# A change to a kernel

A Trainium2 kernel in raw Bass. Each change is traced through the code before it is run; then its result is given, and at the end why.

## The inputs

From the reference program:

~~~python
kernel_name = 'mk_conv_preact_d4_conv_nchw8_r4_8d78a8'
~~~

The reference program's inputs, by name, type and shape:

~~~text
x: float32 [4, 8, 256, 256]
L0_conv_weight: float32 [8, 8, 3, 3]
L0_conv_bias: float32 [8]
L1_conv_weight: float32 [8, 8, 3, 3]
L1_conv_bias: float32 [8]
L2_conv_w1: float32 [8, 256, 1024]
L2_conv_b1: float32 [8, 1024]
L2_conv_w2: float32 [8, 1024, 256]
L2_conv_b2: float32 [8, 256]
L3_conv_weight: float32 [8, 8, 3, 3]
L3_conv_bias: float32 [8]
~~~

## The kernel

This version passes the check below. Parts that the changes do not touch are left out, as marked.

~~~python
from contextlib import ExitStack
import concourse.bass as bass
from concourse import mybir
ALU = mybir.AluOpType
ACT = mybir.ActivationFunctionType
F32 = mybir.dt.float32
F16 = mybir.dt.float16
U32 = mybir.dt.uint32
ds = bass.ds
P = 128
NB, NC, NH, NW = 4, 8, 256, 256
R = 8
W2 = 2
HALF_P = NC * R
NT = NH // R
NJ = NW // W2
IMG = NT * NJ
CH = 512
NCH = IMG // CH
TC = CH // NJ
NPR = NCH // 2
QUAD = 4
NQ = NCH // QUAD
PITCH = NJ + 2
GROUP = 2 * R * W2
EPS = 1e-5
NE, NF = 8, 1024
LAST = NE - 2
ENDING = ((LAST, 0, LAST), (LAST + 1, 0, LAST + 1), (LAST, 1, LAST + 2), (LAST + 1, 1, LAST + 3))
FT = NF // P
DH = W2
NPAIR = NB // 2
TT = 2 * NT
XS, WS, HS = 64.0, 256.0, 16.0
HK = 48
KH = HK + 1
ABOVE, BELOW, THIRD, DEAL = 0, 1, 2, 3
SIDE, EDGE, CWN = P, P + HALF_P, P + 2 * HALF_P
RING = 5
G_RING = 4
G2_BANK, TR_BANK, STAT_BANK = 4, 6, 5
L3_STAT_BANK = (2, 6)
LAST_OUT = ((4, 5), (1, 2))
# ... lines 44 to 47 left out
HCH = CH // 2
WARM_UP = 8
WARM_TILES = 16
THIRDS_BY_ACT = ((10, 0), (10, 1), (11, 0), (11, 1))
RSTD_STEPS = 3
HALO_HALF = 128
X0_CUTS = (0, 3, 5, 7, 8)
PRODUCTS = ((0, 0), (1, 0), (0, 1))
def pieces(g):
    if g == 0:
        return [(0, 1), (1, 1), (2, 2), (4, 1), (5, 1), (6, 2)]
    return [(0, 2), (2, 2), (4, 1), (5, 1), (6, 2)]
PIECES = [(g, i, n) for g in range(12) for i, n in pieces(g)]
PIECE_OF = {(g, i + k): m for m, (g, i, n) in enumerate(PIECES) for k in range(n)}
FIRST_PIECE = {g: PIECE_OF[g, 0] for g in range(12)}
FULL_BY_DVE, LOW_BY_DVE = PIECE_OF[0, 2], PIECE_OF[0, QUAD]
ORDER = [("c", g, i) for g in range(8) for i in range(NCH)]
# ... lines 65 to 70 left out
X_NEW_AT = {k: n + 1 for n, k in enumerate(ORDER)}
PREPARED = {(6, 0, 1): (0, 1), (6, QUAD, 0): (2, 3), (6, QUAD, 1): (4, 5),
            (7, 0, 0): (6, 7), (7, 0, 1): (8, 9), (7, QUAD, 0): (10, 11),
            (7, QUAD, 1): (14, 15)}
IN_LAST_TILES = (12, 13)
POOL_LOW = (3, 5, 7, 9, 11, 13)
EARLY_SUMS = 6
HI_BY_ACT = (1, 3, 5, 6, 7)
def low_by_dve(m):
    return m - sum(k < m for k in POOL_LOW)
def stat_of_step(g):
    return g if g < 8 else g + 4
def image_of_step(g):
    return g % 4
SLOTS = 3
SLOT = [g % SLOTS for g in range(8)] + [g % SLOTS for g in range(4)]
HAD = [max((f for f in range(g) if SLOT[f] == SLOT[g]), default=None) for g in range(12)]
USES = [SLOT[:g].count(SLOT[g]) for g in range(12)]
def bass_program(nc, x, consts, ones, cw, w1, w2, out):
    ctx = ExitStack()
    def at(name, offset, shape, dt):
        return nc.alloc_sbuf_tensor_at(name, shape, dt, offset=offset)
    def sem(name):
        return nc.alloc_semaphore(name)
    base = (nc.sbuf_base + 31) // 32 * 32
    X_OFF = base
    XY_OFF = X_OFF + NB * IMG * 4
    XN_OFF = XY_OFF + NB * IMG * 4
    XN_SLOT = 2 * NT * PITCH * 2
    HALO_OFF = XN_OFF + 2 * XN_SLOT
    CW_OFF = HALO_OFF + 2 * XN_SLOT
    SCR_OFF = CW_OFF + 3 * 2 * CWN * 2
    C_OFF = SCR_OFF + 2 * 2 * CH * 4
    X = at("X", X_OFF, [P, NB * IMG], F32)
    XT = at("XT", XY_OFF, [P, NPAIR, TT, DH, NC, 2, R], F16)
    YT = at("YT", XY_OFF, [P, NPAIR, TT, DH, NC, R], F32)
    XN = [at(f"XN{s}", XN_OFF + s * XN_SLOT, [P, 2, NT, PITCH], F16) for s in range(2)]
    HALO = [at(f"HALO{s}", HALO_OFF + s * XN_SLOT, [P, 2, NT, PITCH], F16) for s in range(2)]
    THIRD_OFF = XY_OFF + 3 * IMG * 4 - 2 * XN_SLOT
    XN.append(at("XN2", THIRD_OFF, [P, 2, NT, PITCH], F16))
    HALO.append(at("HALO2", THIRD_OFF + XN_SLOT, [P, 2, NT, PITCH], F16))
    HID = [at(f"HID{p}", XN_OFF + p * XN_SLOT, [P, 2, FT, CH], F16) for p in range(NPAIR)]
    W1F = at("W1F", HALO_OFF, [P, DH * NF], F32)
    W1S = at("W1S", HALO_OFF + DH * NF * 4, [P, 2, DH * NF], F16)
    W2F = at("W2F", HALO_OFF + XN_SLOT, [P, FT * NW], F32)
    W2S = at("W2S", HALO_OFF + XN_SLOT + FT * NW * 4, [P, 2, FT * NW], F16)
    PRE = at("PRE", XY_OFF + 3 * IMG * 4, [P, NCH, CH], F32)
    PRE3 = at("PRE3", XN_OFF + XN_SLOT, [P, NCH, CH], F32)
    CWF = at("CWF", XY_OFF, [P, 3, CWN], F32)
    CWT = at("CWT", CW_OFF, [P, 2, 3, CWN], F16)
    SCR = at("SCR", SCR_OFF, [P, 2, 2 * CH], F32)
    o = C_OFF
    CONST = at("CONST", o, [P, 2 * P + (FT + DH) * NE], F32); o += (2 * P + (FT + DH) * NE) * 4
    ST = at("ST", o, [P, 4, NCH, 6], F32); o += 4 * NCH * 6 * 4
    MV = at("MV", o, [P, 16, 2], F32); o += 16 * 2 * 4
    SM = at("SM", o, [P, 16, 5], F32); o += 16 * 5 * 4
    SC = at("SC", o, [P, 16, 2], F32); o += 16 * 2 * 4
    RS = at("RS", o, [P, 8], F32); o += 32
    assert o <= nc.sbuf_usable_end, (o, nc.sbuf_usable_end)
    IDF, GRP, BT = CONST[:, 0:P], CONST[:, P:2 * P], CONST[:, 2 * P:]
    HALF = RS[:, 2:3]
    PS = nc.alloc_psum_tensor("PS", [P, 8 * CH], F32)
    def bank(k, p0=0, p1=P):
        if isinstance(k, int):
            return PS[p0:p1, k * CH:(k + 1) * CH]
        return PS[p0:p1, ds(k * CH, CH)]
    def conv_bank(q):
        return q % RING if q < 8 * NCH else L3_BANKS[q - 8 * NCH]
    def stat_psum(n, col):
        k = 0 if n == 13 else L3_STAT_BANK[n - 14] if n > 13 else STAT_BANK
        return PS[:, k * CH + col:k * CH + col + 1]
    def pre(m):
        return PRE[:, m % NCH] if m < 3 * NCH else PRE3[:, m % NCH]
    def xt_part(m, part):
        b, j = m // NCH, m % NCH
        tt = (b % 2) * NT + j * TC
        return XT[:, b // 2, tt:tt + TC, :, :, part, :].rearrange("p t h c r -> p (t h c) r")
    def tr_bank(m):
        return bank(TR_BANK + m % 2).rearrange("p (k r) -> p k r", r=R)
    def yt_part(e, p, dh):
        if isinstance(e, int):
            return YT[:, p, :, dh, e, :]
        return YT[:, p, :, dh, ds(e, 1), :].rearrange("p t e r -> p t (e r)")
    def x_chunk(b, i, n=1):
        return X[:, b * IMG + i * CH:b * IMG + (i + n) * CH]
# ... lines 156 to 185 left out
    pre_mm = sem("pre_mm")
    xt_hi = sem("xt_hi")
    xt_lo = sem("xt_lo")
    xt_whole, xt_lo_pool = sem("xt_whole"), sem("xt_lo_pool")
    w1_hi, w1_ok = sem("w1_hi"), sem("w1_ok")
    w1_first = sem("w1_first")
# ... lines 192 to 199 left out
    def shifted_rows(queue, s, rows, src_rows, by, t0, nt, shift, signal):
        run = (nt - 1) * PITCH + NJ
        src = XN[s][src_rows].rearrange("p k t j -> p k (t j)")
        n = src.shape[0]
        dst = HALO[s][rows:rows + DEAL * (n - 1) + 1:DEAL].rearrange("p k t j -> p k (t j)")
        f = (t0 + by) * PITCH + 1 + shift
        queue.dma_start(dst[:, :, t0 * PITCH:t0 * PITCH + run], src[:, :, f:f + run]
                        ).then_inc(signal, 16)
    def neighbours(t0, t1):
        return ((0, R - 1, -1, max(t0, 1), t1), (1, 0, 1, t0, min(t1, NT - 1)))
    def halo_columns(queue, s, t0, t1, signal, which=(0, 1)):
        for below, row, by, u0, u1 in [neighbours(t0, t1)[k] for k in which]:
            for half in range(2):
                shifted_rows(queue, s, half * HALF_P + (BELOW if below else ABOVE),
                             slice(row, P, R), by, u0, u1 - u0, 0, signal)
    def halo_thirds(queue, s, t0, t1, signal, which=(0, 1)):
        for below, row, by, u0, u1 in [neighbours(t0, t1)[k] for k in which]:
            for half in range(2):
                w = 1 - half
                shifted_rows(queue, s, half * HALF_P + THIRD + DEAL * NC * below,
                             slice(w * HALF_P + row, (w + 1) * HALF_P, R),
                             by, u0, u1 - u0, -1 if w == 1 else 1, signal)
    block = ctx.enter_context(nc.Block())
    @block.sync
    def _(sp):
        def load_image(b, t0, t1, signal):
            sp.dma_start(X[:, b * IMG + t0 * NJ:b * IMG + t1 * NJ], x[b][:, t0 * NJ:t1 * NJ]
                         ).then_inc(signal, 16)
# ... lines 228 to 251 left out
        def load_ones(s):
            rows = HALO[s][HK:HK + HALF_P + 1:HALF_P, 0].rearrange("p t j -> p (t j)")
            sp.wait_ge(zero_ok[s], 4)
            sp.dma_start(rows, ones).then_inc(ones_in[s], 16)
        def load_w1(e):
            if e > 0:
                sp.wait_ge(w1_ok, e)
            sp.dma_start(W1F[:], w1[e if e < NE else e - 2]).then_inc(w1_in, 16)
        def load_w2(e):
            if e > 0:
                sp.wait_ge(w2_ok, e)
            sp.dma_start(W2F[:], w2[e if e < NE else e - 2]).then_inc(w2_in, 16)
# ... lines 264 to 286 left out
        def store(b, i, n=2):
            sp.wait_ge(x_new, X_NEW_AT["c", 8 + b, i + n - 1])
            sp.dma_start(out[b][:, i * CH:(i + n) * CH], x_chunk(b, i, n)).then_inc(out_done, 16)
        def store_half(b, i):
            store(b, i)
            store(b, i + 2)
# ... lines 293 to 302 left out
        halos(11)
        store(NB - 1, 0)
        store(NB - 1, 4, 1)
        store(NB - 1, 6, 1)
        sp.wait_ge(out_done, 16 * (NPR * NB + 2))
    @block.gpsimd
    def _(pool):
        def zero_halo(s, nth):
            for k, p0 in enumerate((0, HALF_P)):
                pool.memset(HALO[s][p0:p0 + HK, :, 0:NT:NT - 1], 0.0).then_inc(zero_ok[s], 1)
                pool.wait_ge(zero_ok[s], 2 * nth + k + 1)
        def zero_pads(s, nth):
            pool.memset(XN[s][:, :, :, 0:PITCH:PITCH - 1], 0.0).then_inc(pads_ok[s], 1)
            pool.wait_ge(pads_ok[s], nth + 1)
        def scale_and_bias(n):
            pool.wait_ge(var_ok, 2 * (n + 1))
            r0, t = RS[:, 0:1], RS[:, 1:2]
            pool.tensor_tensor(r0, SM[:, n, 2:3], HALF, ALU.pow).then_inc(rstd_ok, 1)
            pool.wait_ge(rstd_ok, RSTD_STEPS * n + 1)
            pool.tensor_scalar(t, r0, r0, SM[:, n, 4:5], ALU.mult, ALU.mult).then_inc(rstd_ok, 1)
            pool.wait_ge(rstd_ok, RSTD_STEPS * n + 2)
            pool.tensor_scalar(SC[:, n, 0:1], t, 1.5 * XS, r0, ALU.add, ALU.mult
                               ).then_inc(rstd_ok, 1)
            pool.wait_ge(rstd_ok, RSTD_STEPS * n + 3)
            pool.tensor_tensor(SC[:, n, 1:2], SM[:, n, 3:4], SC[:, n, 0:1], ALU.mult
                               ).then_inc(norm_ok, 1)
# ... lines 329 to 343 left out
        def low_parts(g, first=0, last=None):
            for k in range(len(pieces(g)))[first:last]:
                if FIRST_PIECE[g] + k != LOW_BY_DVE:
                    low_part(FIRST_PIECE[g] + k)
        def pre_chunk(m):
            b, j = m // NCH, m % NCH
            if NCH <= m < 3 * NCH:
                pool.wait_ge(pre_mm, m - NCH + 1)
            if m == 3 * NCH:
                pool.wait_ge(conv_mm, 2 * NCH * 8)
            pool.wait_ge(norm_ok, 8 + b + 1)
            pool.tensor_scalar(pre(m), x_chunk(b, j), SC[:, 8 + b, 0:1], SC[:, 8 + b, 1:2],
                               ALU.mult, ALU.add).then_inc(pre_ok, 1)
# ... lines 357 to 381 left out
        low_parts(7, 3)
        def xt_low(m):
            k = POOL_LOW.index(m)
            pool.wait_ge(xt_whole, k + 1)
            pool.wait_ge(xt_hi, m + 1)
            pool.tensor_tensor(xt_part(m, 1), SCR[:, k % 2, 0:CH], xt_part(m, 0), ALU.subtract
                               ).then_inc(xt_lo_pool, 1)
        for j in range(2, NCH):
            pre_chunk(j)
        scale_and_bias(9)
        for j in range(0, NCH, 2):
            xt_low(3 + j)
            pre_chunk(NCH + j)
            pre_chunk(NCH + j + 1)
        scale_and_bias(10)
        xt_low(11)
        xt_low(13)
        for j in range(NCH):
            pre_chunk(2 * NCH + j)
# ... lines 401 to 424 left out
    def _(act):
# ... lines 426 to 446 left out
            act.activation(SCR[:, m % 2, 0:n * CH], src, ACT.Identity,
                           bias=SC[:, k, 1:2], scale=SC[:, k, 0:1]
                           ).then_inc(xn_ok, 2 if m == FULL_BY_DVE + 1 else 1)
        def slot_free(g):
            act.wait_ge(norm_ok, stat_of_step(g) + 1)
            if HAD[g] is not None:
                s, f = SLOT[g], HAD[g]
                act.wait_ge(conv_mm, 2 * NCH * (f + 1))
                act.wait_ge(halo_a[s], HALO_HALF * USES[g])
                act.wait_ge(halo_b[s], HALO_HALF * USES[g])
            if g == 8:
                act.wait_ge(hid_ok, NE * NPAIR * FT)
            if g == 8:
                act.wait_ge(g2_mm, 4 * (NE - 1) + 2)
            if g == 9:
                act.wait_ge(g2_mm, 4 * NE + 2)
            if g == 10:
                act.wait_ge(ty_mm, 3 * NCH)
        def normalise(g):
            slot_free(g)
            for k in range(len(pieces(g))):
                normalise_piece(FIRST_PIECE[g] + k)
        def xt_high(m):
            act.wait_ge(pre_mm, m + 1)
            act.copy(xt_part(m, 0), tr_bank(m)).then_inc(xt_hi, 1)
            if m in POOL_LOW:
                k = POOL_LOW.index(m)
                if k == 0:
                    act.wait_ge(lo_ok, FIRST_PIECE[8])
                elif k >= 2:
                    act.wait_ge(xt_lo_pool, k - 1)
                act.copy(SCR[:, k % 2, 0:CH], bank(TR_BANK + m % 2)).then_inc(xt_whole, 1)
        def split_high(src, dst, landed, made, e):
            act.wait_ge(landed, 16 * e + 16)
            act.activation(dst[:, 0], src[:], ACT.Copy, scale=WS).then_inc(made, 1)
        def gelu(e, ft, a):
            act.wait_ge(g1_mm, a + 1)
            act.activation(SCR[:, ft % 2, 0:CH], bank(ft % G_RING), ACT.Gelu,
                           bias=BT[:, ds(e * FT + ft, 1)], scale=1.0 / (XS * WS)
                           ).then_inc(gelu_ok, 1)
        def first_hidden():
            for ft in range(FT):
                if ft == 0:
                    act.wait_ge(xt_lo_pool, len(POOL_LOW))
                elif ft >= 2:
                    act.wait_ge(hid_ok, ft - 1)
                gelu(0, ft, ft)
                if ft in HI_BY_ACT:
                    act.wait_ge(gelu_ok, ft + 1)
                    act.activation(HID[0][:, 0, ft], SCR[:, ft % 2, 0:CH], ACT.Copy, scale=HS
                                   ).then_inc(first_hi, 1)
                if ft == 1:
                    split_high(W2F, W2S, w2_in, w2_hi, 0)
        def hidden(e, p):
            for ft in range(FT):
                act.wait_ge(hid_ok, e * 16 + p * FT + (ft - 1))
                gelu(e, ft, e * 16 + p * FT + ft)
        def next_w1(e):
            act.wait_ge(g1_mm, e * 16)
            split_high(W1F, W1S, w1_in, w1_hi, e)
        def result(e, p, dh):
            act.wait_ge(g2_mm, e * 4 + (p * DH + dh + 1))
            act.activation(
                yt_part(e, p, dh),
                bank(G2_BANK + dh).rearrange("p (t r) -> p t r", r=R),
                ACT.Identity, bias=BT[:, ds(e * DH + (NE * FT + dh), 1)],
                scale=1.0 / (HS * WS)).then_inc(yt_ok, 1)
        def results(e):
            for p in range(NPAIR):
                for dh in range(DH):
                    result(e, p, dh)
        act.wait_ge(cw_in, 16)
        act.activation(CWT[:, 0], CWF[:], ACT.Copy, scale=WS).then_inc(cw_hi, 1)
        act.activation(SCR[:, 1, 0:3 * CWN], CWF[:].rearrange("p l k -> p (l k)"), ACT.Copy,
                       scale=WS).then_inc(cw_whole, 1)
        act.wait_ge(cst_in, 16)
        slot_free(0)
        for k in range(6):
            normalise_piece(k)
        for g in range(1, 8):
            normalise(g)
        for m in range(2 * NCH):
            xt_high(m)
            if m == NCH + 1:
                split_high(W1F, W1S, w1_in, w1_hi, 0)
        first_hidden()
        for m in range(2 * NCH, NB * NCH):
            xt_high(m)
            if m == 3 * NCH:
                result(0, 0, 0)
        result(0, 0, 1)
        hidden(0, 1)
        next_w1(1)
        result(0, 1, 0)
        result(0, 1, 1)
        def expert(e):
            act.wait_ge(g2_mm, e * 4)
            split_high(W2F, W2S, w2_in, w2_hi, e)
            with act.Fori(0, NPAIR) as p:
                hidden(e, p)
        with act.Fori(1, LAST) as e:
            expert(e)
            next_w1(e + 1)
            results(e)
        def ending_hidden(k):
            e, p, load = ENDING[k]
            act.wait_ge(g2_mm, 4 * LAST + 2 * k)
            split_high(W2F, W2S, w2_in, w2_hi, load)
            for ft in range(FT):
                a = 16 * LAST + FT * k + ft
                act.wait_ge(hid_ok, a - 1)
                gelu(e, ft, a)
                if p == 1:
                    act.wait_ge(gelu_ok, a + 1)
                    act.activation(HID[k % 2][:, 0, ft], SCR[:, ft % 2, 0:CH], ACT.Copy, scale=HS
                                   ).then_inc(hid_hi, 1)
            if k + 1 < len(ENDING):
                act.wait_ge(g1_mm, 16 * LAST + FT * (k + 1))
                split_high(W1F, W1S, w1_in, w1_hi, load + 1)
        def ending_result(k, dh):
            e, p, _ = ENDING[k]
            act.wait_ge(g2_mm, 4 * LAST + 2 * k + dh + 1)
            act.activation(
                yt_part(e, p, dh),
                bank(G2_BANK + dh).rearrange("p (t r) -> p t r", r=R),
                ACT.Identity, bias=BT[:, e * DH + NE * FT + dh:e * DH + NE * FT + dh + 1],
                scale=1.0 / (HS * WS)).then_inc(yt_ok, 1)
        def last_result(im, dh):
            e, p, _ = ENDING[3]
            act.wait_ge(g2_mm, 4 * NE - 2 + 2 * im + dh + 1)
            act.activation(
                YT[:, p, im * NT:(im + 1) * NT, dh, e, :],
                bank(LAST_OUT[im][dh])[:, 0:HCH].rearrange(
                    "p (t r) -> p t r", r=R),
                ACT.Identity, bias=BT[:, e * DH + NE * FT + dh:e * DH + NE * FT + dh + 1],
                scale=1.0 / (HS * WS)).then_inc(yt_ok, 1)
        for k in range(len(ENDING) - 1):
            ending_hidden(k)
            for dh in range(DH):
                ending_result(k, dh)
        ending_hidden(3)
# ... lines 588 to 592 left out
        for k in range(2, 5):
            normalise_piece(FIRST_PIECE[8] + k)
        for dh in range(DH):
            last_result(1, dh)
        def store(b, i, n=2):
            act.wait_ge(x_new, X_NEW_AT["c", 8 + b, i + n - 1])
            act.dma_start(out[b][:, i * CH:(i + n) * CH], x_chunk(b, i, n)
                          ).then_inc(out_done, 16)
        def last_thirds(g, half):
            s = SLOT[g]
            act.wait_ge(pads_ok[s], 2)
            act.wait_ge(zero_ok[s], 4)
            act.wait_ge(conv_mm, 2 * NCH * (HAD[g] + 1))
            act.wait_ge(lo_ok, PIECE_OF[g, NCH - 1 if half else QUAD] + 1)
            halo_thirds(act, s, half * NT // 2, (half + 1) * NT // 2, (halo_a, halo_b)[half][s])
# ... lines 608 to 613 left out
        store(2, 6)
        store(NB - 1, 2)
        store(NB - 1, 5, 1)
        store(NB - 1, 7, 1)
    @block.vector
    def _(dve):
        bn_count = [0]
        def stats_chunk(n, src, slot):
            dve.bn_stats(ST[:, n % 4, slot], src).then_inc(bn_ok, 1)
            bn_count[0] += 1
        def aggregate(n):
            dve.wait_ge(bn_ok, bn_count[0])
            dve.bn_aggr(MV[:, n], ST[:, n % 4].rearrange("p c s -> p (c s)")
                        ).then_inc(mv_ok, 1)
        def deviation(n):
            dve.wait_ge(mean_mm, n + 1)
            mean = stat_psum(n, 0)
            dve.tensor_tensor(SM[:, n, 0:1], MV[:, n, 0:1], mean, ALU.subtract
                              ).then_inc(dev_ok, 1)
            dve.tensor_scalar(SM[:, n, 3:4], mean, -1.0, None, ALU.mult).then_inc(dev_ok, 1)
            dve.wait_ge(dev_ok, 2 * n + 2)
            dve.scalar_tensor_tensor(out=SM[:, n, 1:2], in0=SM[:, n, 0:1],
                                     scalar=SM[:, n, 0:1], in1=MV[:, n, 1:2],
                                     op0=ALU.mult, op1=ALU.add).then_inc(spread_ok, 1)
        def variance(n):
            dve.wait_ge(var_mm, n + 1)
            dve.tensor_scalar(SM[:, n, 2:3], stat_psum(n, 1), EPS, None, ALU.add
                              ).then_inc(var_ok, 1)
            dve.tensor_scalar(SM[:, n, 4:5], stat_psum(n, 1), EPS, -0.5 * XS, ALU.add, ALU.mult
                              ).then_inc(var_ok, 1)
        def input_stats(b, i):
            if b == 0:
                if i in X0_CUTS:
                    dve.wait_ge(x0_in[X0_CUTS.index(i)], 16)
            elif b == 1:
                dve.wait_ge(x1_in[i // 4], 16)
            else:
                dve.wait_ge(x2_in if b == 2 else x3_in, 16)
            stats_chunk(b, x_chunk(b, i), i)
        def conv_update(g, i):
            q, xc = NCH * g + i, x_chunk(image_of_step(g), i)
            dve.wait_ge(conv_mm, 4 * (q // 2 + 1))
            dve.scalar_tensor_tensor(out=xc, in0=bank(conv_bank(q)), scalar=1.0 / (XS * WS),
                                     in1=xc, op0=ALU.mult, op1=ALU.add).then_inc(x_new, 1)
        def conv_stats(g, i):
            dve.wait_ge(x_new, X_NEW_AT["c", g, i])
            stats_chunk(4 + g, x_chunk(image_of_step(g), i), i)
        def xt_low(m):
            if m in POOL_LOW:
                return
            dve.wait_ge(xt_hi, m + 1)
            dve.tensor_tensor(xt_part(m, 1), tr_bank(m), xt_part(m, 0), ALU.subtract
                              ).then_inc(xt_lo, 1)
        def mlp_chunk(b, i):
            m = NCH * b + i
            xc = x_chunk(b, i)
            dve.wait_ge(ty_mm, m + 1)
            dve.tensor_tensor(xc, bank(TR_BANK + m % 2), xc, ALU.add).then_inc(x_new, 1)
            dve.wait_ge(x_new, X_NEW_AT["y", b, i])
            stats_chunk(12 + b, xc, i)
        def split_low(src, dst, landed, high, made, e):
            dve.wait_ge(landed, 16 * e + 16)
            dve.wait_ge(high, e + 1)
            dve.scalar_tensor_tensor(out=dst[:, 1], in0=src[:], scalar=WS, in1=dst[:, 0],
                                     op0=ALU.mult, op1=ALU.subtract).then_inc(made, 1)
# ... lines 679 to 681 left out
        deviation(0)
        variance(0)
        for i in range(NCH):
            input_stats(1, i)
        aggregate(1)
        def first_whole():
            g, i, n = PIECES[FULL_BY_DVE]
            dve.wait_ge(norm_ok, 1)
            dve.wait_ge(lo_ok, FULL_BY_DVE - 1)
            dve.tensor_scalar(SCR[:, FULL_BY_DVE % 2, 0:n * CH], x_chunk(0, i, n), SC[:, 0, 0:1],
                              SC[:, 0, 1:2], ALU.mult, ALU.add).then_inc(first_full, 1)
        def first_low():
            g, i, n = PIECES[LOW_BY_DVE]
            rows = slice(i * TC, (i + n) * TC)
            dve.wait_ge(hi_ok, LOW_BY_DVE + 1)
            dve.wait_ge(xn_ok, LOW_BY_DVE + 1)
            dve.tensor_tensor(XN[0][:, 1, rows, 1:NJ + 1],
                              SCR[:, LOW_BY_DVE % 2, 0:n * CH].rearrange("p (t j) -> p t j", j=NJ),
                              XN[0][:, 0, rows, 1:NJ + 1], ALU.subtract).then_inc(first_lo, 1)
        first_whole()
        deviation(1)
        first_low()
        variance(1)
        for i in range(NCH):
            input_stats(2, i)
        aggregate(2)
        for i in range(NCH):
# ... lines 709 to 711 left out
            if i == 4:
                variance(2)
        aggregate(3)
        def updates(g, i, n):
            for k in range(n):
                conv_update(g, i + k)
        def stats(g, i, n):
            for k in range(n):
                conv_stats(g, i + k)
        for g in range(EARLY_SUMS):
            for i in range(0, NCH, QUAD):
                updates(g, i, QUAD)
                if i > 0:
                    variance(3 + g)
                stats(g, i, QUAD)
                if i == 0:
                    deviation(3 + g)
            aggregate(4 + g)
        updates(6, 0, QUAD)
        xt_low(0)
        xt_low(1)
        deviation(9)
        stats(6, 0, 2)
        variance(9)
        stats(6, 2, 2)
        xt_low(2)
        updates(6, QUAD, QUAD)
        xt_low(4)
        stats(6, QUAD, QUAD)
        aggregate(10)
        xt_low(6)
        updates(7, 0, QUAD)
        xt_low(8)
        deviation(10)
        stats(7, 0, 2)
        variance(10)
        def first_w1(half, made):
            cols = slice(half * NF // 2, (half + 1) * NF // 2)
            whole = W1F.rearrange("p (h f) -> p h f", h=DH)[:, :, cols]
            high, low = (W1S[:, k].rearrange("p (h f) -> p h f", h=DH)[:, :, cols]
                         for k in range(2))
            dve.wait_ge(w1_in, 16)
            dve.wait_ge(w1_hi, 1)
            dve.scalar_tensor_tensor(out=low, in0=whole, scalar=WS, in1=high, op0=ALU.mult,
                                     op1=ALU.subtract).then_inc(made, 1)
        first_w1(0, w1_first)
        xt_low(10)
        stats(7, 2, 1)
        xt_low(12)
        updates(7, QUAD, 2)
        xt_low(14)
        xt_low(15)
        updates(7, QUAD + 2, 2)
        first_w1(1, w1_ok)
        stats(7, 3, 1)
        def hidden(e, p, extra=None, first=False):
            if not first:
                dve.wait_ge(g2_mm, e * 4 + (2 * p - 2))
            for ft in range(FT):
                a = e * 16 + (p * FT + ft)
                if first and p == 0 and ft in HI_BY_ACT:
                    dve.wait_ge(first_hi, HI_BY_ACT.index(ft) + 1)
                else:
                    dve.wait_ge(gelu_ok, a + 1)
                    dve.tensor_scalar(HID[p][:, 0, ft], SCR[:, ft % 2, 0:CH], HS, None, ALU.mult
                                      ).then_inc(hid_hi, 1)
                    if first and p == 0:
                        dve.wait_ge(hid_hi, ft + 1 - sum(k < ft for k in HI_BY_ACT))
                    else:
                        dve.wait_ge(hid_hi, a + 1 - len(HI_BY_ACT))
                dve.scalar_tensor_tensor(out=HID[p][:, 1, ft], in0=SCR[:, ft % 2, 0:CH],
                                         scalar=HS, in1=HID[p][:, 0, ft], op0=ALU.mult,
                                         op1=ALU.subtract).then_inc(hid_ok, 1)
                if extra is not None:
                    extra(ft)
        def next_w1(e):
            split_low(W1F, W1S, w1_in, w1_hi, w1_ok, e)
        def w2_parts(e):
            split_low(W2F, W2S, w2_in, w2_hi, w2_ok, e)
        def in_first(ft):
            if ft == 1:
                conv_stats(7, QUAD)
                w2_parts(0)
            if ft in (3, 4, 5):
                conv_stats(7, QUAD + ft - 2)
            if ft == 5:
                aggregate(11)
            if ft >= 5:
                xt_low(2 * NCH + ft - 5)
            if ft == 6:
                deviation(11)
            if ft == 7:
                variance(11)
        hidden(0, 0, in_first, first=True)
        for m in range(2 * NCH + 3, NB * NCH):
            xt_low(m)
        dve.wait_ge(pre_mm, NB * NCH)
        hidden(0, 1, first=True)
        next_w1(1)
        with dve.Fori(1, LAST) as e:
            w2_parts(e)
            for p in range(NPAIR):
                hidden(e, p)
            next_w1(e + 1)
        def ending_hidden(k, extra=None):
            e, p, load = ENDING[k]
            dve.wait_ge(g2_mm, 4 * LAST + 2 * k - 2)
            for ft in range(FT):
                a = 16 * LAST + FT * k + ft
                if p == 0:
                    dve.wait_ge(gelu_ok, a + 1)
                    dve.tensor_scalar(HID[k % 2][:, 0, ft], SCR[:, ft % 2, 0:CH], HS, None,
                                      ALU.mult).then_inc(hid_hi, 1)
                dve.wait_ge(hid_hi, a + 1 - len(HI_BY_ACT))
                dve.scalar_tensor_tensor(out=HID[k % 2][:, 1, ft], in0=SCR[:, ft % 2, 0:CH],
                                         scalar=HS, in1=HID[k % 2][:, 0, ft], op0=ALU.mult,
                                         op1=ALU.subtract).then_inc(hid_ok, 1)
                if extra is not None:
                    extra(ft)
            if k + 1 < len(ENDING):
                next_w1(load + 1)
        def in_third(ft):
            if ft in (4, 7):
                mlp_chunk(0, (4, 7).index(ft))
        def in_fourth(ft):
            if ft == 2:
                mlp_chunk(1, 2)
                variance(12)
            if ft in (4, 6):
                mlp_chunk(1, ft // 2 + 1)
        w2_parts(LAST)
        ending_hidden(0)
        w2_parts(LAST + 1)
        ending_hidden(1)
        w2_parts(LAST + 2)
        ending_hidden(2, in_third)
        for i in range(2, NCH):
            mlp_chunk(0, i)
        aggregate(12)
        mlp_chunk(1, 0)
        mlp_chunk(1, 1)
        deviation(12)
        w2_parts(LAST + 3)
        ending_hidden(3, in_fourth)
        for i in range(5, NCH):
            mlp_chunk(1, i)
        aggregate(13)
        deviation(13)
        mlp_chunk(2, 0)
        variance(13)
        for i in range(1, NCH):
            mlp_chunk(2, i)
        aggregate(14)
        mlp_chunk(3, 0)
        def last_updates(g, i, n):
            for k in range(QUAD):
                conv_update(g, i + k)
                if n is not None and k == 0:
                    deviation(n)
                if n is not None and k == 1:
                    variance(n)
        last_updates(8, 0, 14)
        mlp_chunk(3, 1)
# ... lines 875 to 884 left out
        conv_update(9, 3)
        variance(15)
        last_updates(9, QUAD, None)
        for g in range(10, 12):
# ... lines 889 to 891 left out
    def _(pe):
        def group_mean(n):
            pe.wait_ge(mv_ok, n + 1)
            if n == 12:
                pe.wait_ge(yt_ok, 4 * NE - 2)
            elif n == 13:
                pe.wait_ge(gelu_ok, NE * NPAIR * FT)
            elif n == 14:
                pe.wait_ge(yt_ok, 4 * NE + 2)
            elif n == 15:
                pe.wait_ge(x_new, X_NEW_AT["y", 3, 6])
            elif n >= 1:
                pe.wait_ge(var_ok, 2 * n)
            pe.matmul(stat_psum(n, 0), GRP, MV[:, n, 0:1], start=True, stop=True
                      ).then_inc(mean_mm, 1)
        def group_variance(n):
            pe.wait_ge(spread_ok, n + 1)
            pe.matmul(stat_psum(n, 1), GRP, SM[:, n, 1:2], start=True, stop=True
                      ).then_inc(var_mm, 1)
        def centre(g, i):
# ... lines 912 to 930 left out
            to, rows = bank(conv_bank(q)), slice(i * TC, (i + 1) * TC)
            for n, (part, w) in enumerate(((0, 0), (0, 1), (1, 0))):
                if n == 0:
                    pe.wait_ge(hi_ok, PIECE_OF[g, i] + 1)
                if n == 2 and (g, i) == (0, QUAD):
                    pe.wait_ge(first_lo, 1)
                elif n == 2:
                    pe.wait_ge(lo_ok, PIECE_OF[g, i] + 1)
                pe.matmul(to, CWT[:, w, l, 0:P], XN[s][:, part, rows, 1:NJ + 1],
                          start=(n == 0), stop=False)
        def sides(g, i, part, w, signal=None):
            s, l, k = SLOT[g], g // 4, conv_bank(NCH * g + i)
            rows, last = slice(i * TC, (i + 1) * TC), signal is conv_mm
            odd = pe.matmul(bank(k, HALF_P, P), CWT[0:HALF_P, w, l, SIDE:EDGE],
                            XN[s][0:HALF_P, part, rows, 2:NJ + 2], start=False, stop=last)
            even = pe.matmul(bank(k, 0, HALF_P), CWT[HALF_P:P, w, l, SIDE:EDGE],
                             XN[s][HALF_P:P, part, rows, 0:NJ], start=False, stop=last)
            if signal is not None:
                even.then_inc(signal, 1)
                odd.then_inc(signal, 1)
        def halo(g, i, part, w, signal=None):
            s, l, k = SLOT[g], g // 4, conv_bank(NCH * g + i)
            rows, last = slice(i * TC, (i + 1) * TC), signal is conv_mm
            kh = KH if part == 0 else HK
            even = pe.matmul(bank(k, 0, HALF_P), CWT[0:kh, w, l, EDGE:CWN],
                             HALO[s][0:kh, part, rows, 0:NJ], start=False, stop=last)
            odd = pe.matmul(bank(k, HALF_P, P), CWT[HALF_P:HALF_P + kh, w, l, EDGE:CWN],
                            HALO[s][HALF_P:HALF_P + kh, part, rows, 0:NJ],
                            start=False, stop=last)
            if signal is not None:
                even.then_inc(signal, 1)
                odd.then_inc(signal, 1)
        def tiles(g, i0, between=None):
            arrived = halo_a if i0 == 0 else halo_b
            pe.wait_ge(arrived[SLOT[g]], HALO_HALF * (USES[g] + 1))
            crossed = 2 * (NCH * g + i0)
            for a, b, signal in ((0, 1, cross_mm), (2, 3, cross_mm),
                                 (1, 0, conv_mm), (3, 2, conv_mm)):
                if (a, b) == (1, 0) and between is not None:
                    between()
                if signal is conv_mm:
                    crossed += 4
                    pe.wait_ge(cross_mm, crossed)
                for n, (part, w) in enumerate(PRODUCTS):
                    sides(g, i0 + a, part, w, signal if n == 2 else None)
                    halo(g, i0 + b, part, w, signal if n == 2 else None)
        def before_step(g):
            if g == 0:
                pe.wait_ge(cw_ok, 1)
            pe.wait_ge(pads_ok[SLOT[g]], 1 if g < 8 else 2)
            pe.wait_ge(zero_ok[SLOT[g]], 2 if g < 8 else 4)
            pe.wait_ge(ones_in[SLOT[g]], 16 if g < 8 else 32)
        def pre_transposes(m):
            pe.wait_ge(pre_ok, m + 1)
            if m - 2 in POOL_LOW:
                pe.wait_ge(xt_whole, POOL_LOW.index(m - 2) + 1)
            elif m >= 2:
                pe.wait_ge(xt_lo, low_by_dve(m - 1))
            to = bank(TR_BANK + m % 2)
            for t in range(TC):
                mm = pe.transpose(to[:, t * P:(t + 1) * P],
                                  pre(m)[:, t * NJ:(t + 1) * NJ], IDF)
            mm.then_inc(pre_mm, 1)
        def result_transposes(b, i):
            m = NCH * b + i
            if m < 2:
                pe.wait_ge(xt_lo, low_by_dve(NB * NCH))
                pe.wait_ge(yt_ok, 4 * NE - 4)
            else:
                pe.wait_ge(x_new, X_NEW_AT["y", (m - 2) // NCH, (m - 2) % NCH])
            if b >= 2:
                pe.wait_ge(yt_ok, 4 * NE + 2 * (b - 2))
            to = bank(TR_BANK + m % 2)
            for t in range(TC):
                tt = (b % 2) * NT + i * TC + t
                mm = pe.transpose(to[:, t * NJ:(t + 1) * NJ],
                                  YT[:, b // 2, tt].rearrange("p h c r -> p (h c r)"), IDF)
            mm.then_inc(ty_mm, 1)
        def first_product(ft, h, part, w, start=False, stop=False):
            return pe.matmul(bank(ft % G_RING),
                             W1S[:, w, h * NF + ft * P:h * NF + (ft + 1) * P],
                             XT[:, 0, :, h, 0, part, :], start=start, stop=stop)
        def first_tile(ft):
            if ft == 0:
                pe.wait_ge(w1_first, 1)
                pe.wait_ge(xt_hi, 2 * NCH)
            if ft == FT // 2:
                pe.wait_ge(w1_ok, 1)
            for h in range(DH):
                for w in range(2):
                    first_product(ft, h, 0, w, start=(h == 0 and w == 0))
            if ft == 0:
                return
            if ft == 1:
                pe.wait_ge(xt_lo, low_by_dve(2 * NCH))
                pe.wait_ge(xt_lo_pool, len(POOL_LOW))
            for t in ((0, 1) if ft == 1 else (ft,)):
                for h in range(DH):
                    mm = first_product(t, h, 1, 0, stop=(h == DH - 1))
                mm.then_inc(g1_mm, 1)
        def hidden(e, p, between=None, part_of_end=None):
            for ft in range(FT):
                if part_of_end is None:
                    a, load = e * 16 + (p * FT + ft), e
                else:
                    a, load = 16 * LAST + FT * part_of_end + ft, ENDING[part_of_end][2]
                if isinstance(e, int) and a < G_RING:
                    pe.wait_ge(x_new, X_NEW_AT["c", 7, NCH - G_RING + a])
                else:
                    pe.wait_ge(gelu_ok, a - (G_RING - 1))
                if isinstance(e, int) and e == 0 and p == 0:
                    first_tile(ft)
                    continue
                if ft == 0:
                    pe.wait_ge(w1_ok, load + 1)
                    if isinstance(e, int) and e == 0:
                        pe.wait_ge(xt_lo, low_by_dve(2 * NCH * (p + 1)))
                        pe.wait_ge(xt_lo_pool, len(POOL_LOW))
                n = 0
                for h in range(DH):
                    for part, w in ((0, 0), (1, 0), (0, 1)):
                        if isinstance(e, int):
                            rhs = XT[:, p, :, h, e, part, :]
                        else:
                            rhs = XT[:, p, :, h, ds(e, 1), part, :].rearrange(
                                "p t e r -> p t (e r)")
                        mm = pe.matmul(
                            bank(ft % G_RING),
                            W1S[:, w, h * NF + ft * P:h * NF + (ft + 1) * P],
                            rhs, start=(n == 0), stop=(n == 3 * DH - 1))
                        n += 1
                mm.then_inc(g1_mm, 1)
                if between is not None:
                    between(ft)
        def output(e, p, h, between=None, part_of_end=None):
            k = p * DH + h
            if part_of_end is None:
                done, ready, load, slot = e * 4 + k, e * 16 + p * FT, e, p
            else:
                done, ready = 4 * LAST + 2 * part_of_end + h, 16 * LAST + FT * part_of_end
                load, slot = ENDING[part_of_end][2], part_of_end % 2
            if isinstance(e, int) and 4 * e + k == 0:
                pe.wait_ge(x_new, X_NEW_AT["c", 7, NCH - 1])
            elif isinstance(e, int) and 4 * e + k == 1:
                pe.wait_ge(var_ok, 2 * 12)
            else:
                pe.wait_ge(yt_ok, done - 1)
            for ft in range(FT):
                if h == 0:
                    pe.wait_ge(hid_ok, ready + (ft + 1))
                if ft == 0 and h == 0:
                    pe.wait_ge(w2_ok, load + 1)
                for part, w in ((0, 0), (1, 0), (0, 1)):
                    mm = pe.matmul(bank(G2_BANK + h),
                                   W2S[:, w, ft * NW + h * P:ft * NW + (h + 1) * P],
                                   HID[slot][:, part, ft],
                                   start=(ft == 0 and part == 0 and w == 0),
                                   stop=(ft == FT - 1 and w == 1))
                if between is not None:
                    if ft == FT - 1:
                        mm.then_inc(g2_mm, 1)
                    between(ft)
            if between is None:
                mm.then_inc(g2_mm, 1)
        def last_output(im, h):
            done, ready = 4 * NE - 2 + h, NE * NPAIR * FT - FT
            if im == 0:
                pe.wait_ge(yt_ok, done - 1)
            if im == 0 and h == 1:
                pe.wait_ge(var_ok, 2 * 13)
            if im == 1:
                pe.wait_ge(gelu_ok, NE * NPAIR * FT)
            half = slice(im * HCH, (im + 1) * HCH)
            for ft in range(FT):
                if im == 0 and h == 0:
                    pe.wait_ge(hid_ok, ready + ft + 1)
                if im == 0 and h == 0 and ft == 0:
                    pe.wait_ge(w2_ok, ENDING[3][2] + 1)
                for part, w in PRODUCTS:
                    mm = pe.matmul(bank(LAST_OUT[im][h])[:, 0:HCH],
                                   W2S[:, w, ft * NW + h * P:ft * NW + (h + 1) * P],
                                   HID[1][:, part, ft, half],
                                   start=(ft == 0 and part == 0 and w == 0),
                                   stop=(ft == FT - 1 and w == 1))
                if ft == FT - 1:
                    mm.then_inc(g2_mm, 1)
                in_last_output(im, h, ft)
        def expert(e):
            for p in range(NPAIR):
                hidden(e, p)
            for p in range(NPAIR):
                for h in range(DH):
                    output(e, p, h)
        pe.wait_ge(cst_in, 16)
        group_mean(0)
        group_variance(0)
        for _ in range(WARM_UP):
            pe.matmul(PS[:, 0:P], GRP, IDF, start=True, stop=True)
        def keep_warm(n):
            for _ in range(n):
                pe.matmul(bank(TR_BANK), CWT[:, 0, 0, 0:P], XN[0][:, 0, 0:TC, 1:NJ + 1],
                          start=True, stop=True)
        def in_last_tiles():
            for m in IN_LAST_TILES:
                pre_transposes(m)
        before_step(0)
        centre(0, 0)
        keep_warm(2)
        centre(0, 1)
        keep_warm(3)
        group_mean(1)
        keep_warm(4)
        group_variance(1)
        keep_warm(2)
        centre(0, 2)
        centre(0, 3)
        centre(0, 4)
        keep_warm(WARM_TILES)
        group_mean(2)
        keep_warm(WARM_TILES // 4)
        group_variance(2)
        tiles(0, 0)
        for i in range(QUAD + 1, NCH):
            centre(0, i)
        group_mean(3)
        tiles(0, QUAD)
        group_variance(3)
        for g in range(1, 8):
            before_step(g)
            for i in range(0, NCH, QUAD):
                for k in range(QUAD):
                    centre(g, i + k)
                    if i > 0 and k == 2 and g >= EARLY_SUMS:
                        group_variance(3 + g)
                if i > 0 and g < EARLY_SUMS:
                    group_mean(3 + g)
                for m in PREPARED.get((g, i, 0), ()):
                    pre_transposes(m)
                tiles(g, i, in_last_tiles if (g, i) == (7, QUAD) else None)
                if i > 0 and g < EARLY_SUMS:
                    group_variance(3 + g)
                if i == 0 and g >= EARLY_SUMS:
                    group_mean(3 + g)
                for m in PREPARED.get((g, i, 1), ()):
                    pre_transposes(m)
        TRANSPOSED_AT = (0, 1, 3, 4, 5, 6, 7, 8, 9, 10, 11, 12, 13, 14, 15, 15)
        def in_first_output(ft):
            place = h * FT + ft
            if place == 2:
                group_mean(11)
            if place == 5:
                group_variance(11)
            for k, at_place in enumerate(TRANSPOSED_AT):
                if at_place == place:
                    pre_transposes(2 * NCH + k)
        hidden(0, 0)
        for h in range(DH):
            output(0, 0, h, in_first_output)
        hidden(0, 1)
        for h in range(DH):
            output(0, 1, h)
        with pe.Fori(1, LAST) as e:
            expert(e)
        def in_third_hidden(ft):
            if ft in (4, 7):
                result_transposes(0, (4, 7).index(ft))
        def in_third_output(ft):
            places = (1, 3, 7, 9, 11, 13, 14, 15)
            if h * FT + ft in places:
                m = 2 + places.index(h * FT + ft)
                result_transposes(m // NCH, m % NCH)
        def in_fourth_hidden(ft):
            if ft == 0:
                group_mean(12)
            if ft in (2, 4, 6):
                result_transposes(1, 1 + ft // 2)
            if ft == 2:
                group_variance(12)
        def in_last_output(im, h, ft):
            at_place = (im, h, ft)
            if (im, h) == (0, 0) and ft in (1, 3, 5):
                result_transposes(1, 5 + ft // 2)
            if at_place == (1, 0, 2):
                group_mean(13)
            if at_place == (1, 0, 7):
                group_variance(13)
            if at_place in LAST_PLACES:
                result_transposes(2, LAST_PLACES.index(at_place))
        LAST_PLACES = ((1, 0, 5), (1, 0, 7), (1, 1, 2), (1, 1, 6))
        between = ((None, None), (None, None), (in_third_hidden, in_third_output))
        for k, (e, p, _) in enumerate(ENDING[:3]):
            hidden(e, p, between[k][0], k)
            for h in range(DH):
                output(e, p, h, between[k][1], k)
        hidden(NE - 1, 1, in_fourth_hidden, 3)
        for im in range(2):
            for h in range(DH):
                last_output(im, h)
        def results(b, first, last):
            for i in range(first, last + 1):
                result_transposes(b, i)
        def last_centres(g, first, last):
            for i in range(first, last + 1):
                centre(g, i)
        results(2, 4, 5)
        before_step(8)
        last_centres(8, 0, 1)
        results(2, 6, 6)
# ... lines 1239 to 1265 left out
CONVS = ("L0", "L1", "L3")
# ... lines 1267 to 1293 left out
def kernel(**inputs):
    import concourse.bacc as bacc
    import numpy as np
    from concourse.bass_utils import run_bass_kernel_spmd
    nc = bacc.Bacc("TRN2", target_bir_lowering=False, num_devices=1)
    given = {name: np.asarray(a) for name, a in inputs.items()}
    arrays = {}
    tiled = given["x"].reshape(NB, NC, NT, R, NJ, W2)
    arrays["x"] = tiled.transpose(0, 5, 1, 3, 2, 4).reshape(NB, P, IMG)
    same = np.arange(P) % HALF_P // (2 * R)
    group = np.where(same[:, None] == same[None, :], np.float32(1.0 / GROUP), np.float32(0.0))
    b1 = given["L2_conv_b1"].reshape(NE * FT, P).transpose(1, 0)
    b2 = given["L2_conv_b2"].reshape(NE, NJ, DH).transpose(1, 0, 2).reshape(P, NE * DH)
    arrays["consts"] = np.concatenate([np.eye(P, dtype=np.float32), group, b1, b2], 1)
    arrays["conv_bands"] = conv_bands(np, [given[f"{l}_conv_weight"] for l in CONVS],
                                      [given[f"{l}_conv_bias"] for l in CONVS])
    arrays["ones"] = np.full((W2, NT * PITCH), XS, np.float16)
    arrays["w1"] = given["L2_conv_w1"].reshape(NE, P, DH * NF)
    w2 = given["L2_conv_w2"].reshape(NE, FT, P, NJ, DH)
    arrays["w2"] = w2.transpose(0, 2, 1, 4, 3).reshape(NE, P, FT * NW)
    arrays = {name: np.ascontiguousarray(a) for name, a in arrays.items()}
    t = {name: nc.dram_tensor(name, a.shape, F16 if name == "ones" else F32,
                              kind="ExternalInput").ap() for name, a in arrays.items()}
    out = nc.dram_tensor("out", (NB, P, IMG), F32, kind="ExternalOutput").ap()
    bass_program(nc, t["x"], t["consts"], t["ones"], t["conv_bands"], t["w1"], t["w2"], out)
    y = np.asarray(run_bass_kernel_spmd(nc, [arrays], core_ids=[0]).results[0]["out"])
    y = y.reshape(NB, W2, NC, R, NT, NJ).transpose(0, 2, 4, 3, 5, 1)
    return np.ascontiguousarray(y.reshape(NB, NC, NH, NW))
~~~

## The check

Each version is built for the chip and then run in the instruction-level simulator with its race detector on. The run must end, and the outputs must be finite and agree with the reference within bounds. A version can fail by a data race, a semaphore race, a deadlock, NaN or inf, wrong values, a read of memory that it has not written, or a refusal by the build. The simulator fills memory that was never written with NaN and refuses most reads of bytes that still belong to an earlier tile.

## Change 1, to the kernel above

~~~diff
--- before.py
+++ after.py
@@ -497,6 +497,8 @@
                                    ).then_inc(first_hi, 1)
                 if ft == 1:
                     split_high(W2F, W2S, w2_in, w2_hi, 0)
+                if ft >= FT - 2:
+                    xt_high(2 * NCH + ft - (FT - 2))
         def hidden(e, p):
             for ft in range(FT):
                 act.wait_ge(hid_ok, e * 16 + p * FT + (ft - 1))
@@ -530,7 +532,7 @@
             if m == NCH + 1:
                 split_high(W1F, W1S, w1_in, w1_hi, 0)
         first_hidden()
-        for m in range(2 * NCH, NB * NCH):
+        for m in range(2 * NCH + 2, NB * NCH):
             xt_high(m)
             if m == 3 * NCH:
                 result(0, 0, 0)
@@ -800,10 +802,10 @@
                 xt_low(2 * NCH + ft - 5)
             if ft == 6:
                 deviation(11)
-            if ft == 7:
-                variance(11)
         hidden(0, 0, in_first, first=True)
-        for m in range(2 * NCH + 3, NB * NCH):
+        xt_low(2 * NCH + 3)
+        variance(11)
+        for m in range(2 * NCH + 4, NB * NCH):
             xt_low(m)
         dve.wait_ge(pre_mm, NB * NCH)
         hidden(0, 1, first=True)
@@ -1006,27 +1008,27 @@
                 mm = pe.transpose(to[:, t * NJ:(t + 1) * NJ],
                                   YT[:, b // 2, tt].rearrange("p h c r -> p (h c r)"), IDF)
             mm.then_inc(ty_mm, 1)
-        def first_product(ft, h, part, w, start=False, stop=False):
+        def first_product(p, ft, h, part, w, start=False, stop=False):
             return pe.matmul(bank(ft % G_RING),
                              W1S[:, w, h * NF + ft * P:h * NF + (ft + 1) * P],
-                             XT[:, 0, :, h, 0, part, :], start=start, stop=stop)
-        def first_tile(ft):
+                             XT[:, p, :, h, 0, part, :], start=start, stop=stop)
+        def first_tile(p, ft):
             if ft == 0:
                 pe.wait_ge(w1_first, 1)
-                pe.wait_ge(xt_hi, 2 * NCH)
+                pe.wait_ge(xt_hi, 2 * NCH * (p + 1))
             if ft == FT // 2:
                 pe.wait_ge(w1_ok, 1)
             for h in range(DH):
                 for w in range(2):
-                    first_product(ft, h, 0, w, start=(h == 0 and w == 0))
+                    first_product(p, ft, h, 0, w, start=(h == 0 and w == 0))
             if ft == 0:
                 return
             if ft == 1:
-                pe.wait_ge(xt_lo, low_by_dve(2 * NCH))
+                pe.wait_ge(xt_lo, low_by_dve(2 * NCH * (p + 1)))
                 pe.wait_ge(xt_lo_pool, len(POOL_LOW))
             for t in ((0, 1) if ft == 1 else (ft,)):
                 for h in range(DH):
-                    mm = first_product(t, h, 1, 0, stop=(h == DH - 1))
+                    mm = first_product(p, t, h, 1, 0, stop=(h == DH - 1))
                 mm.then_inc(g1_mm, 1)
         def hidden(e, p, between=None, part_of_end=None):
             for ft in range(FT):
@@ -1038,14 +1040,11 @@
                     pe.wait_ge(x_new, X_NEW_AT["c", 7, NCH - G_RING + a])
                 else:
                     pe.wait_ge(gelu_ok, a - (G_RING - 1))
-                if isinstance(e, int) and e == 0 and p == 0:
-                    first_tile(ft)
+                if isinstance(e, int) and e == 0:
+                    first_tile(p, ft)
                     continue
                 if ft == 0:
                     pe.wait_ge(w1_ok, load + 1)
-                    if isinstance(e, int) and e == 0:
-                        pe.wait_ge(xt_lo, low_by_dve(2 * NCH * (p + 1)))
-                        pe.wait_ge(xt_lo_pool, len(POOL_LOW))
                 n = 0
                 for h in range(DH):
                     for part, w in ((0, 0), (1, 0), (0, 1)):
@@ -1173,16 +1172,13 @@
                     group_mean(3 + g)
                 for m in PREPARED.get((g, i, 1), ()):
                     pre_transposes(m)
-        TRANSPOSED_AT = (0, 1, 3, 4, 5, 6, 7, 8, 9, 10, 11, 12, 13, 14, 15, 15)
         def in_first_output(ft):
             place = h * FT + ft
-            if place == 2:
+            pre_transposes(2 * NCH + place)
+            if place == 3:
                 group_mean(11)
-            if place == 5:
+            if place == 6:
                 group_variance(11)
-            for k, at_place in enumerate(TRANSPOSED_AT):
-                if at_place == place:
-                    pre_transposes(2 * NCH + k)
         hidden(0, 0)
         for h in range(DH):
             output(0, 0, h, in_first_output)
~~~

### Trace

1. The diff, hunk by hunk.
 - ACT `first_hidden`: after ft = 6 and 7 it adds `xt_high(16)` and `xt_high(17)`. These wait on pre_mm, read PSUM banks 6 and 7, write XT part 0 and increment xt_hi.
 - ACT main line: the later `xt_high` loop starts at 18 instead of 16.
 - DVE: `variance(11)` leaves `in_first`. After `hidden(0, 0, ...)` come `xt_low(19)`, `variance(11)`, then a loop from 20. This touches var_mm, var_ok, SM, bank 5, xt_lo and banks 6/7.
 - PE `first_product`/`first_tile`: they gain p, with waits on xt_hi, xt_lo and w1_ok, in banks 0 to 3.
 - PE `hidden`: e = 0, p = 1 now goes through `first_tile`, and two waits leave the general path.
 - PE `in_first_output`: `pre_transposes(16 + place)` comes first, `group_mean(11)` moves to place 3 and `group_variance(11)` to place 6. This touches banks 6/7 and 5, and pre_mm, mean_mm and var_mm.

2. Can ACT block at the new `xt_high(16)`? It waits `pre_mm >= 17`. PE gives that at place 0 of `output(0, 0, 0)`, after `hid_ok >= 1` and `w2_ok >= 1`. PE reaches there once `hidden(0, 0)` ends, whose last tile waits `gelu_ok >= 7 - 3 = 4`. ACT issued four gelus long before ft = 6. w2_ok comes from DVE's `w2_parts(0)` at ft = 1. `pre_transposes(16)` has m - 2 = 14, outside POOL_LOW, so it waits `xt_lo >= low_by_dve(15) = 15 - 6 = 9`. DVE has done 0, 1, 2, 4, 6, 8, 10, 12, 14, 15 before its hidden loop, which is ten. The wait can be met.

3. Does DVE at ft = 5 block ACT before that? After hid_ok reaches 6, `in_first(5)` runs `conv_stats`, `aggregate(11)` and `xt_low(16)`, the last waiting `xt_hi >= 17`. ACT's `gelu(0, 6, 6)` needs only `hid_ok >= 5`, its first_hi copy needs its own gelu, and then `xt_high(16)` runs. So DVE proceeds, and xt_lo becomes 11.

4. At ft = 6 DVE waits `first_hi >= 4`, which ACT gave before `xt_high(16)`; hid_ok becomes 7. `xt_low(17)` waits `xt_hi >= 18`. ACT's gelu 7 needs hid_ok 6, then `xt_high(17)` needs `pre_mm >= 18`. PE place 1 transposes m = 17 after `xt_lo >= low_by_dve(16) = 10`, already met. xt_lo becomes 12.

5. `deviation(11)` then waits `mean_mm >= 12`, now given at place 3. Before it PE runs `pre_transposes(18)`, needing xt_lo 11, and `pre_transposes(19)`, needing `low_by_dve(18) = 12`. Both counts are reached before DVE arrives at the deviation. `group_mean(11)` waits `mv_ok >= 12`, from the aggregate at ft = 5, and `var_ok >= 22`, from statistic 10. It closes, and spread_ok becomes 12.

6. Bank reuse on this stretch: `pre_transposes(18)` overwrites bank 6 after `xt_low(16)` has counted, and that DVE read itself waited for ACT's `xt_high(16)`. So no PE write meets a reader there, which satisfies the Trainium skill's PSUM page, which wants engines ordered by bank and quadrant. The statistic writes bank 5 while `output(0, 0, 0)` writes bank 4, and h = 1 into bank 5 waits `var_ok >= 24`.

7. At ft = 7 DVE waits `first_hi >= 5`, makes hid_ok 8, and runs `xt_low(18)`, waiting `xt_hi >= 19`. ACT's loop now starts at 18 and needs `pre_mm >= 19`, met at place 2. xt_lo becomes 13. Then `xt_low(19)` needs xt_hi 20, and ACT gets pre_mm 20 from place 3. xt_lo becomes 14.

8. DVE's next instruction is in `variance(11)`: `dve.wait_ge(var_mm, n + 1)`, which is var_mm >= 12. Which PE instruction gives the twelfth? Only `group_variance` increments var_mm, and statistic 11 is called at place 6. What does PE need up to there?
 - Place 4, m = 20: `low_by_dve(19) = 13`, met.
 - Place 5, m = 21: `low_by_dve(20) = 14`, met by `xt_low(19)`.
 - Place 6, m = 22: `pre_transposes(2 * NCH + place)` stands above `if place == 6`. Here m - 2 = 20 is not in POOL_LOW, so it waits `xt_lo >= low_by_dve(21) = 21 - 6 = 15`.

9. Can xt_lo reach 15? Its increments are DVE's `xt_low` calls outside POOL_LOW: ten early ones, then 16, 17, 18, 19, which make 14. The fifteenth is `xt_low(20)`, first trip of `for m in range(2 * NCH + 4, NB * NCH)`, and that stands after `variance(11)` on DVE. Pool's low parts increment xt_lo_pool instead, so they cannot fill the count.
 Hence PE at place 6 waits for `xt_low(20)`, DVE waits before it for var_mm 12, and var_mm 12 lies behind PE's wait in PE program order. The cycle is closed.

10. Does any other order rescue it? Both are semaphore waits in their engine's stream, and the later instruction is not issued past them. ACT can run `xt_high(20)` and `xt_high(21)` (pre_mm 21 and 22 are given), then stops at `xt_high(22)`. None of that touches xt_lo or var_mm. In the earlier form `group_variance(11)` stood at place 5 before that place's transposes, so it needed only `xt_low(17)` behind it.

11. The remaining place is `first_tile(1, ft)`. It waits `xt_hi >= 32`, `xt_lo >= low_by_dve(32) = 26` and the pool count before the low products. Tile 0 leaves bank 0 open while tile 1 opens bank 1, so no `start` clears another group's bits. The two waits taken out of `hidden` reappear there with the same counts. PE never arrives at it.

12. Weighing: the early ACT chunks, bank reuse and the split products close. The fault is the cycle between PE's `pre_transposes(22)` at place 6 and DVE's `variance(11)` ahead of `xt_low(20)`. It depends on program order and counts alone, so every schedule meets it, before any output is stored. The forecast is a deadlock.

Verdict before the run: it deadlocks (chance of passing: 2 in 100).

### Result

The version deadlocked.

~~~text
DeadlockException: Deadlock detected!
simulate(): machine quiescent with 51 timeline(s) still parked — deadlock:
  core 0 I-1100: parked on SemWait { wait: SyncWait { sync_type: semaphore, id: 150, ant_name: Some("pre_mm"), wait_mode: sem_ge_imm, wait_value: Some(23), wait_reg: None }, receive_overhead_ns: 8 }
  core 0 I-2128: parked on SemWait { wait: SyncWait { sync_type: semaphore, id: 137, ant_name: Some("var_mm"), wait_mode: sem_ge_imm, wait_value: Some(12), wait_reg: None }, receive_overhead_ns: 7 }
[cut]
~~~

## Trying a fix

Steps 8 to 10 found this cycle: `pre_mm` 23 is ACT's `xt_high(22)`, `var_mm` 12 is DVE's `variance(11)`, and PE's own line is cut. `group_variance(11)` must precede `pre_transposes(22)`; place 5, behind chunk 21, supplies that and keeps DVE's new order.

~~~diff
--- before.py
+++ after.py
@@ -1178,5 +1178,5 @@
             if place == 3:
                 group_mean(11)
-            if place == 6:
+            if place == 5:
                 group_variance(11)
         hidden(0, 0)
~~~

Chunk 21 needs `xt_lo` 14, which `xt_low(19)` gives before `variance(11)`. The statistic then needs `spread_ok` 12, whose mean comes at place 3, so `var_mm` 12 no longer depends on `xt_low(20)`. Bank 5 stays guarded by `var_ok` 24. The risk is a fault the deadlock hid in `first_tile(1, ft)`, but its counts `xt_hi` 32 and `xt_lo` 26 are reachable and its open tiles lie in separate banks. A pass is likely. Chance of passing: 92 in 100.

The patched version passed the check.

The pass confirms that the cycle was the fault and that the waits behind it can be met; the patched version was not run on a chip. The patch cures the deadlock and adds no wait. It gives up only the move of `group_variance(11)` to place 6, one place of the change. The early ACT chunks and the split products for p = 1 passed together, and no run tested either alone.

## Why change 1 failed

A counted wait can be met only if its count is reached without any increment that stands, in its engine's program order, behind a wait that this one holds up, directly or through other engines. The rule comes from the code's waits.

Before the change DVE ran `variance(11)` ahead of `xt_low(19)`, and `group_variance(11)` needed no low part past `xt_low(17)`, which protected these lines. A chip would hang too: the Trainium skill's page on debugging hangs names an unsatisfiable set of semaphore waits as a cause.

The trace in hindsight. Steps 8 and 9 decided it, and both hold. Step 10's "then stops at `xt_high(22)`" agrees with the message. Step 6's reuse of banks 6 and 7 was reached in the failing run, but its wait at h = 1 and step 11's split products for p = 1 were not. The patched version contains all of them, so its pass settles them for the simulator only.

To carry over. When one engine's wait stands ahead of its own counted work, compare the count that the partner engine needs before the awaited increment with the count already made by that point, including the partner's statements placed above that increment in the same callback.
